# A change to a kernel

A Trainium2 kernel in raw Bass. Each change is traced through the code before it is run; then its result is given, and at the end why.

## The inputs

The reference program's inputs, by name, type and shape:

~~~text
x: float32 [12500, 256]
src: int32 [200000]
dst: int32 [200000]
L0_gnn_eps: float32 [1]
L0_gnn_W1: float32 [256, 512]
L0_gnn_b1: float32 [512]
L0_gnn_W2: float32 [512, 256]
L0_gnn_b2: float32 [256]
L0_gnn_gamma: float32 [256]
L0_gnn_beta: float32 [256]
L0_ffn_gate_w: float32 [256, 8]
L0_ffn_gate_b: float32 [8]
L0_ffn_w1: float32 [8, 256, 1024]
L0_ffn_b1: float32 [8, 1024]
L0_ffn_w2: float32 [8, 1024, 256]
L0_ffn_b2: float32 [8, 256]
~~~

## The kernel

This version passes the check below. Parts that the changes do not touch are left out, as marked.

~~~python
import itertools
import math
from contextlib import ExitStack
from dataclasses import dataclass
import numpy as np
import concourse.bass as bass
from concourse import mybir
ALU = mybir.AluOpType
ACT = mybir.ActivationFunctionType
AX = mybir.AxisListType
RMAX = bass.bass_isa.ReduceOp.max
F32 = mybir.dt.float32
# ... lines 13 to 16 left out
D = 256
# ... lines 18 to 25 left out
QT = 4
QN = QT * P
NQ = -(-N // QN)
# ... lines 29 to 64 left out
R5 = 5
# ... lines 66 to 96 left out
def closed_before(group):
    return max([0] + [QN * (q + 1) for q, (it, r) in AT.items() if it * RG + r <= group])
# ... lines 99 to 107 left out
def walk(engine, stages, count, ring):
# ... lines 109 to 114 left out
    with engine.Fori(1, count // ring - 1) as it:
        for j in range(ring):
            for stage, lag in stages:
                stage(it * ring + j - lag, (j - lag) % ring, it if j >= lag else it - 1)
    for s in range(count - ring, count + max(lag for _, lag in stages)):
        step(s)
def wait_count(engine, sem, value, register, step=1):
    if isinstance(value, int):
        engine.wait_ge(sem, value)
    else:
        engine.wait_ge(sem, register)
        engine.reg_add(register, register, step)
def counter(engine, name, start):
    register = engine.alloc_register(name)
    engine.reg_mov(register, start)
    return register
def at(q, n=1):
    return bass.ds(q * n, n)
def kernel_program(nc, x, src, dst, src_tail, dst_tail, eps, W1, b1, W2, b2, gamma, beta, gate_w, gate_b,
                   w1, xb1, w2, xb2, out):
    table = nc.dram_tensor("table", (P, NB, 2 * D), F16, kind="Internal").ap()
# ... lines 136 to 138 left out
    with ExitStack() as whole:
# ... lines 140 to 148 left out
        with ExitStack() as gnn:
            def hold(name, shape, dt):
                return gnn.enter_context(nc.sbuf_tensor(name, shape, dt))
            nodes = hold("nodes", [P, NQ, QT * D], F32)
# ... lines 153 to 155 left out
            with ExitStack() as edges:
# ... lines 157 to 159 left out
                plan = Plan(
                    cold=lend("cold", [P, NG * GT], F32), key=lend("key", [P, HT], F32), low=lend("low", [P, HT], F32),
# ... lines 162 to 172 left out
                with ExitStack() as signals:
                    norm = stage_norm(nc, signals, x, src, dst, src_tail, dst_tail, eps, b1, b2, gamma, beta, table,
                                      rows_of, targets, ident, epsc, nodes, plan, halves, w1f, w2f, W1s, W2s, b1s, b2s,
                                      gam, bet)
                    halves.taken = NG + HG
                    fixed = stage_edges(nc, norm, halves, table, rows_of, targets, buf, ident, nodes, plan, stats, w1f, w2f, W1, W2, W1s,
                                W2s, b1s, b2s)
            signals = whole.enter_context(ExitStack())
            route = stage_route(nc, signals, x, gate_w, gate_b, buf, out, ident, epsc, nodes, stats, gam, bet, w1, xb1, w2,
# ... lines 182 to 201 left out
        assert self.taken <= 4 * DK * F
        names = "abcd"[:len(shape)]
        return part.bitcast(dt).rearrange(f"p ({' '.join(names)}) -> p {' '.join(names)}",
                                          **dict(zip(names, shape)))
@dataclass
class Plan:
    cold: object
    key: object
    low: object
    words: object
    cols: object
    unit: object
    least: object
    above: object
    below: object
    upper: object
    lower: object
    general: object
    base: object
    iota: object
    ring: object
    selfs: object
    counts: object
@dataclass
class Norm:
    sync: object
    gpsimd: object
    scalar: object
    vector: object
# ... lines 231 to 236 stand in the diff
def flat32(tensor):
    return tensor[:, :, :].rearrange("p a b -> p (a b)")
def stage_norm(nc, signals, x, src, dst, src_tail, dst_tail, eps, b1, b2, gamma, beta, table, rows_of, targets,
               ident, epsc, nodes, plan, halves, w1f, w2f, W1s, W2s, b1s, b2s, gam, bet):
    with ExitStack() as ctx:
        def sb(name, shape, dt):
            return ctx.enter_context(nc.sbuf_tensor(name, shape, dt))
        def sem(name):
            return signals.enter_context(nc.semaphore(name))
        xin = flat32(plan.counts).bitcast(F32)[:, 0:R5 * QT * D].rearrange("p (r t d) -> p r t d", r=R5, t=QT)
        src_all = flat32(w1f).bitcast(I32)[:, 0:EP]
        dsti = flat32(w2f).bitcast(I32)[:, 0:EP]
        ranges_of = flat32(w1f).bitcast(I32)[:, EP:EP + NP]
        pair = halves.lend(F16, R5, QT, 2 * D)
        st = halves.lend(F32, R5, QT, 6)
        mv = halves.lend(F32, R5, QT, 2)
        sd = halves.lend(F32, R5, QT)
        off = halves.lend(F32, R5, QT)
        rsl = halves.lend(F32, R5, QT)
        row_no = halves.lend(I32, EP)
        epsl = sb("n_epsl", [P, 1], F32)
        epsb = sb("n_epsb", [P, 1], F32)
        ends = sb("n_ends", [P, 2 * NP + 2 * HT], F32)
        most = sb("n_most", [P, 2 * NP + 2 * HT], F32)
        rest = flat32(plan.counts).bitcast(F32)[:, R5 * QT * D:]
        kone = rest[:, 0:HT]
        block = rest[:, HT:HT + 2 * NP].bitcast(I32).rearrange("p (a n) -> p a n", a=2)
        block8 = rest[:, HT + 2 * NP:HT + 2 * NP + 2 * NG].rearrange("p (a n) -> p a n", a=2)
        hot_min = flat32(W2s)[:, 0:HT]
        bound = flat32(W2s)[:, HT:HT + NG]
        gmin = flat32(W1s)[:, 0:HG]
        gmini = flat32(W1s).bitcast(I32)[:, HG:2 * HG]
        spans = flat32(W1s)[:, 2 * HG:2 * HG + NG]
        spani = flat32(W1s).bitcast(I32)[:, 2 * HG + NG:2 * HG + 2 * NG]
        blocki = flat32(W2s).bitcast(I32)[:, HT + NG:HT + 3 * NG].rearrange("p (a g) -> p a g", a=2)
        high = block[:, 0, 0:HT]
        WRONGS = (HT - 1, HG, HT - 16, NG, NU, 1, SINGLE)
        wrong = [ends[:, sum(WRONGS[:i]):sum(WRONGS[:i + 1])] for i in range(len(WRONGS))]
        worst = sb("n_worst", [P, 1], F32)
        ok = sb("n_ok", [P, 1], F32)
        okm1 = sb("n_okm1", [P, 1], F32)
        place = sb("n_place", [P, 1], F32)
        first = sb("n_first", [P, NU], F32)
        turnf = sb("n_turnf", [P, NU], I32)
        s_x = [sem(f"n_x{j}") for j in range(R5)]
        s_tab = [sem(f"n_tab{j}") for j in range(R5)]
# ... lines 283 to 297 stand in the diff
                else:
                    sp.dma_start(xin[:, j, :, :],
# ... lines 300 to 316 stand in the diff
                    load(it * R5 + j, j, it)
            sp.wait_ge(s_dst, 32)
            sp.dma_start(targets, dsti).then_inc(s_kept, 16)
            sp.wait_ge(s_rows, 1)
            sp.dma_start(rows_of, row_no[:, :]).then_inc(s_kept, 16)
            for q in range(NQ - R5, NQ):
                store(q - R5, q % R5, q // R5 - 1)
                load(q, q % R5, q // R5)
            for q in range(NQ - R5, NQ):
                store(q, q % R5, q // R5)
            for j in range(R5):
                sp.wait_ge(s_tab[j], 16 * (NQ // R5))
            sp.wait_ge(s_kept, 32)
        def norm_gpsimd(pool):
            nc.gpsimd.memset(src_all[:, EFULL:EP], 0).then_inc(s_pad, 1)
            nc.gpsimd.memset(dsti[:, EFULL:EP], PAD_DST).then_inc(s_pad, 1)
            nc.gpsimd.memset(epsl[:, :], EPS / X_SCALE**2).then_inc(s_epsc, 1)
            nc.gpsimd.memset(epsc[:, :], EPS).then_inc(s_const, 1)
            nc.gpsimd.memset(ident[:, :], 0.0).then_inc(s_id, 1)
            for a, b, least in BOUNDS:
                nc.gpsimd.memset(bound[:, a:b], float(least)).then_inc(s_const, 1)
            nc.gpsimd.iota(place[:, :], pattern=[[0, 1]], base=0, channel_multiplier=1,
                           allow_small_or_imprecise_dtypes=True).then_inc(s_const, 1)
            nc.gpsimd.iota(plan.base[:, :], pattern=[[P, NB]], base=0, channel_multiplier=0,
                           allow_small_or_imprecise_dtypes=True).then_inc(s_const, 1)
            nc.gpsimd.iota(plan.iota[:, :], pattern=[[1, KEY]], base=0, channel_multiplier=0,
                           allow_small_or_imprecise_dtypes=True).then_inc(s_const, 1)
            for half in range(2):
                nc.gpsimd.iota(plan.ring[:, half * P:(half + 1) * P], pattern=[[1, P]], base=0,
                               channel_multiplier=0, allow_small_or_imprecise_dtypes=True).then_inc(s_const, 1)
# ... lines 347 to 354 stand in the diff
            with nc.allow_non_contiguous_dma(reason="small vectors"):
                for tile, vector in ((b1s, b1), (b2s, b2), (gam, gamma), (bet, beta)):
                    act.dma_start(tile[:, :], vector.rearrange("(c p) -> p c", p=P)).then_inc(s_w, 16)
            def std(q, j, rnd):
                act.wait_ge(s_var, q + 1)
                nc.scalar.activation(sd[:, j, :], mv[:, j, :, 1], ACT.Sqrt, scale=1.0 / X_SCALE**2,
# ... lines 361 to 373 stand in the diff
            normed = counter(act, "n_normed", R5)
            walk(act, [(std, 0), (parts, 1)], NQ, R5)
            act.wait_ge(s_w, 64)
        def norm_vector(dve):
            dve.wait_ge(s_eps, 16)
# ... lines 379 to 384 stand in the diff
                ins.then_inc(s_rng, 1)
                dve.wait_ge(s_rng, link[0])
            def also(ins):
                link[0] += 1
                ins.then_inc(s_rng, 1)
            def stat(q, j, rnd):
                if isinstance(q, int) and q == NQ - 1:
                    dve.wait_ge(s_x[j], 16 * rnd + 32)
                else:
                    dve.wait_ge(s_x[j], rnd * 16 + 16)
                for t in range(QT):
                    ins = nc.vector.bn_stats(st[:, j, t, :], xin[:, j, t, :])
                ins.then_inc(s_stat, 1)
                wait_count(dve, s_stat, q + 1, stat_seen)
                for t in range(QT):
                    ins = nc.vector.bn_aggr(mv[:, j, t, :], st[:, j, t, :])
                ins.then_inc(s_var, 1)
            def norm(q, j, rnd):
                dve.wait_ge(s_std, q + 1)
                nc.vector.reciprocal(rsl[:, j, :], sd[:, j, :]).then_inc(s_rst, 1)
# ... lines 405 to 413 stand in the diff
            def extremes():
                dve.wait_ge(s_dst, 32)
                also(nc.vector.tensor_copy(plan.cold[:, :], dsti[:, HT:EP]))
                then(nc.vector.tensor_copy(ends[:, hot_to], dsti[:, 0:HT]))
                for tiles, a, b in ((ends[:, hot_to], 0, HT // PT), (plan.cold[:, :], HT // PT, NP)):
                    by_four = tiles.rearrange("p (g t) -> p g t", t=PT)
                    also(nc.vector.tensor_reduce(ends[:, a:b], by_four, AX.X, ALU.min))
                    also(nc.vector.tensor_reduce(ends[:, NP + a:NP + b], by_four, AX.X, ALU.max))
                dve.wait_ge(s_rng, link[0])
                also(nc.vector.tensor_scalar(ends[:, 0:NP], ends[:, 0:NP], -1.0, None, ALU.mult))
                then(nc.vector.tensor_scalar(ends[:, hot_from], ends[:, hot_to], -1.0, None, ALU.mult))
                dve.sem_inc(s_ends, 1)
            def sources():
                dve.wait_ge(s_src, 32)
                then(nc.vector.tensor_scalar(row_no[:, :], src_all, 7, None, ALU.arith_shift_right))
                also(nc.vector.tensor_copy(high, row_no[:, 0:HT]))
                then(nc.vector.scalar_tensor_tensor(out=plan.low[:, :], in0=row_no[:, 0:HT], scalar=-float(P),
                                                    in1=src_all[:, 0:HT], op0=ALU.mult, op1=ALU.add))
                then(nc.vector.tensor_scalar(src_all, src_all, float(NB), None, ALU.mult))
                then(nc.vector.scalar_tensor_tensor(out=row_no[:, :], in0=row_no[:, :], scalar=1.0 - NB * P,
                                                    in1=src_all, op0=ALU.mult, op1=ALU.add))
                dve.sem_inc(s_rows, 1)
                then(nc.vector.scalar_tensor_tensor(out=kone, in0=high, scalar=float(TW), in1=ends[:, hot_to],
                                                    op0=ALU.mult, op1=ALU.add))
            def windows():
                dve.wait_ge(s_most, 1)
                dve.wait_ge(s_const, CONSTS)
                hot_max = most[:, hot_to]
                then(nc.vector.tensor_scalar(hot_min, most[:, hot_from], -1.0, None, ALU.mult))
# ... lines 443 to 445 left out
                also(nc.vector.tensor_tensor(wrong[0], hot_max[:, 0:HT - 1], hot_min[:, 1:HT], ALU.subtract))
                for t0, n, g, g0 in PHASES:
                    also(nc.vector.scalar_tensor_tensor(
                        out=wrong[1][:, g0:g0 + n // g], in0=hot_max[:, t0 + g - 1:t0 + n:g], scalar=-float(TW - 1),
                        in1=hot_min[:, t0:t0 + n:g], op0=ALU.add, op1=ALU.subtract))
                also(nc.vector.scalar_tensor_tensor(out=wrong[2], in0=hot_max[:, 0:HT - 16], scalar=1.0,
                                                    in1=hot_min[:, 16:HT], op0=ALU.add, op1=ALU.subtract))
                for u in range(NU):
                    also(nc.vector.scalar_tensor_tensor(
                        out=wrong[4][:, u:u + 1], in0=hot_max[:, FIRST[u + 1] - 1:FIRST[u + 1]],
                        scalar=-float(P - 1), in1=hot_min[:, FIRST[u]:FIRST[u] + 1], op0=ALU.add,
                        op1=ALU.subtract))
                also(nc.vector.tensor_scalar(wrong[5], hot_max[:, HT - 1:HT], float(HOT_END - 1), None, ALU.subtract))
# ... lines 459 to 464 left out
                also(nc.vector.tensor_scalar(okm1[:, :], ok[:, :], 1.0, None, ALU.subtract))
# ... lines 466 to 468 left out
            def words():
# ... lines 470 to 484 left out
                then(nc.vector.tensor_tensor(spani, block8[:, 1, :], plan.least[:, :], ALU.subtract))
# ... lines 486 to 496 left out
                then(nc.vector.tensor_scalar(spans, spans, float(IDLE), None, ALU.subtract))
                also(nc.vector.tensor_scalar(plan.words[:, :], spans, ok[:, 0:1], float(IDLE), ALU.mult, ALU.add))
                for u in range(NU):
                    also(nc.vector.tensor_scalar(first[:, u:u + 1], hot_min[:, FIRST[u]:FIRST[u] + 1],
                                                 ok[:, 0:1], None, ALU.mult))
                dve.wait_ge(s_rng, link[0])
                then(nc.vector.tensor_copy(plan.unit[:, :], first[:, :]))
                then(nc.vector.tensor_scalar(turnf[:, :], plan.unit[:, :], P - 1, None, ALU.bitwise_and))
                then(nc.vector.tensor_scalar(plan.upper[:, :], turnf[:, :], place[:, 0:1], 1.0 / X_SCALE, ALU.is_le,
                                             ALU.mult))
                also(nc.vector.tensor_scalar(plan.lower[:, :], plan.upper[:, :], -1.0, 1.0 / X_SCALE, ALU.mult,
                                             ALU.add))
            def columns():
                for t0, n, g, g0 in PHASES:
                    for i in range(g):
                        also(nc.vector.tensor_tensor(kone[:, t0 + i:t0 + n:g], kone[:, t0 + i:t0 + n:g],
                                                     gmin[:, g0:g0 + n // g], ALU.subtract))
                dve.wait_ge(s_rng, link[0])
                also(nc.vector.tensor_scalar(plan.key[:, :], kone, ok[:, 0:1], okm1[:, 0:1], ALU.mult, ALU.add))
                also(nc.vector.tensor_scalar(plan.cold[:, :], plan.cold[:, :], ok[:, 0:1], okm1[:, 0:1], ALU.mult,
                                             ALU.add))
            def ranges(q, j, rnd):
                if not isinstance(q, int):
                    return
                if q == 3:
                    extremes()
                if q == 4:
                    sources()
            walk(dve, [(stat, 0), (norm, 1), (low, 2), (ranges, 0)], NQ, R5)
            windows()
            words()
# ... lines 528 to 534 stand in the diff
        def sb(name, shape, dt):
            return ctx.enter_context(nc.sbuf_tensor(name, shape, dt))
        def psum(name, shape, dt):
            return ctx.enter_context(nc.psum_tensor(name, shape, dt))
        def sem(name):
            return ctx.enter_context(nc.semaphore(name))
        OR = 6
        BANKS = 4
        LAST = P * -(-(N - (NQ - 1) * QN) // P)
        ZR = 2
        ZEROS = NX * SLOTS // (P * ZR)
        COUNT_ZEROS = -(-HI * CW // (2 * ZR * ROW))
        OWN = 17
        part = flat32(w1f).bitcast(F16)[:, 0:2 * XK * 2 * D].rearrange("p (r k d) -> p r k d", r=2, k=XK)
        tall = flat32(w2f).bitcast(F16)[:, 0:OR * OH].rearrange("p (r c) -> p r c", r=OR)
        ranges_of = flat32(w1f).bitcast(I32)[:, EP:EP + NP]
        counts = plan.counts
        got = halves.lend(F16, RG, GT, 2 * D)
        idx = halves.lend(I32, 2, RG * GT)
        zero = halves.lend(F32, ZR * ROW)
        ends = list(itertools.accumulate((0, NX, NB, P // 2, P // 2)))
        assert ends[-1] <= ZR * ROW
        fixed = Fixed(zero[:, ends[0]:ends[1]], zero[:, ends[1]:ends[2]], zero[:, ends[2]:ends[3]].bitcast(F16),
                      zero[:, ends[3]:ends[4]].bitcast(F16))
        hot = halves.lend(F16, 2, GT, P)
        hT = sb("e_hT", [P, DK, QN], F32)
        some_rows = flat32(hT).bitcast(F16).rearrange("p (t d) -> p t d", t=PT)
        hrow = hT[:, :, :].rearrange("p k (t d) -> p (k t) d", d=D)
        mid = sb("e_mid", [P, H1C, QN], F32)
        rel = sb("e_rel", [P, 2, GT], F32)
# ... lines 565 to 586 left out
        blocks_of = nodes[:, :, :].rearrange("p q (t d) -> p (q t) d", d=D)
        def block_no(number):
            return at(nc.s_assert_within(number, 0, NB - 1, skip_runtime_bounds_check_because="stage_norm makes it"))
        def group_no(number):
            return at(nc.s_assert_within(number, 0, NG - 1, skip_runtime_bounds_check_because="an iteration's group"))
# ... lines 592 to 612 left out
        with nc.Block() as block:
            @block.sync
            def _(sp):
                norm.sync(sp)
# ... lines 617 to 621 left out
                sp.wait_ge(norm.s_plan, 1)
                with sp.If(general_rounds(sp) > 0):
                    with sp.Fori(0, general_rounds(sp)) as g:
                        sp.wait_ge(s_pfree, g + 1)
                        sp.dma_start(some[:, 0, :], rows_of[:, at(g, PT)]).then_inc(s_pin, 16)
                        sp.dma_start(some[:, 1, :], targets[:, at(g, PT)]).then_inc(s_pin, 16)
                def clear(n):
                    sp.dma_start(buf[at(n, P * ZR), :].rearrange("(p r) d -> p (r d)", p=P), zero[:, :]).then_inc(s_zeroed, 16)
# ... lines 630 to 647 left out
            def _(pool):
                norm.gpsimd(pool)
                pool.wait_ge(norm.s_kept, 32)
# ... lines 651 to 660 left out
                pinned = counter(pool, "pinned", 32)
                pool.wait_ge(norm.s_plan, 1)
                with pool.If(general_rounds(pool) > 0):
                    with pool.Fori(0, general_rounds(pool)):
# ... lines 665 to 671 left out
                done = counter(pool, "done", 2)
                free = counter(pool, "free", 1)
                have = [counter(pool, "have_even", 32), counter(pool, "have_odd", 16)]
                with pool.Fori(0, SINGLE // RG // 2):
# ... lines 676 to 682 left out
                with pool.Fori(0, (NG // RG - SINGLE // RG - 1) // 2):
# ... lines 684 to 705 left out
            def _(pe):
                turn = counter(pe, "turn", 1)
                pe.sem_inc(s_pfree, 1)
                pe.wait_ge(s_init, 1)
                pe.wait_ge(norm.s_plan, 1)
                pe.wait_ge(norm.s_id, 2)
                with pe.If(general_rounds(pe) > 0):
                    with pe.Fori(0, general_rounds(pe)) as g:
                        first, end_ = block_range(pe, pe.value_load(ranges_of[0:1, at(g)], min_val=0, max_val=1 << 14))
                        pe.wait_ge(s_pgot, g * (16 * PT) + 16 * PT)
                        with pe.Fori(first, end_):
# ... lines 717 to 742 left out
                def gathered(n, r):
                    word = pe.value_load(plan.words[0:1, at(n * RG + r)], min_val=0, max_val=1 << 21)
# ... lines 745 to 747 left out
                    with pe.Fori(0, left):
# ... lines 749 to 799 left out
                        for j in range(H1C):
                            ins = nc.tensor.matmul(up[:, c, 0:width], W2s[:, j, c * P:(c + 1) * P], mid[:, j, 0:width],
                                                   start=(j == 0), stop=(j == H1C - 1))
                    ins.then_inc(s_down, 1)
                def quad_steps(step):
                    if step in TURN_AT:
                        turn_rows(TURN_AT[step])
                    if step in UP_AT:
                        product_up(UP_AT[step])
                    if step in DOWN_AT:
                        product_down(DOWN_AT[step])
                pe.reg_mov(turn, SINGLE + 1)
                pe.wait_ge(s_w, 32)
                for n in range(NIT):
                    for r in range(RG):
                        for t in tiles_at(n, r):
                            count(t)
                        if n * RG + r < SINGLE:
                            gathered_once(n * RG + r)
                        elif n * RG + r < NG:
                            gathered(n, r)
                        for number in pieces_at(n, r):
                            piece(number)
                        quad_steps(n * RG + r)
                for step in LATE:
                    quad_steps(step)
                turn_rows(NQ - 1)
                product_up(NQ - 1, LAST)
                product_down(NQ - 1, LAST)
            @block.scalar
# ... lines 830 to 835 stand in the diff
                                         scale=plan.selfs[:, 0:1]).then_inc(s_own, 1)
                def blank(u):
                    if u == 0:
                        act.wait_ge(s_zero, 1)
                    else:
                        act.wait_ge(s_used, u * (MIX * RG * PIECES + 1) + 2)
                    all_counts = counts[:, :, :].rearrange("p k c -> p (k c)").bitcast(F32)
                    for i in range(COUNT_ZEROS):
                        a, b = i * ZR * ROW, min((i + 1) * ZR * ROW, HI * CW // 2)
                        nc.scalar.activation(all_counts[:, a:b], zero[:, 0:b - a], ACT.Identity).then_inc(s_blank, 1)
                def columns(q, width=QN):
                    k = ORDER.index(q)
                    act.wait_ge(s_turn, k + 1)
                    nc.scalar.activation(hT[:, :, 0:width], up[:, :, 0:width], ACT.Identity).then_inc(s_hT, 1)
                def hidden(q, width=QN):
                    k = ORDER.index(q)
                    for c in range(H1C):
                        act.wait_ge(s_up, k * H1C + (c + 1))
                        nc.scalar.activation(mid[:, c, 0:width], up[:, c % 2, 0:width], ACT.Relu,
                                             bias=b1s[:, c:c + 1]).then_inc(s_mid, 1)
                def results(q, width=QN):
                    k = ORDER.index(q)
                    act.wait_ge(s_down, k + 1)
                    for c in range(DK):
                        nc.scalar.activation(nodes[:, q, c * QN:c * QN + width], up[:, c, 0:width], ACT.Identity,
                                             bias=b2s[:, c:c + 1]).then_inc(s_h2, 1)
                def quad_steps(step):
                    if step in TURN_AT:
                        columns(TURN_AT[step])
                    if step in UP_AT:
                        hidden(UP_AT[step])
                    if step in DOWN_AT:
                        results(DOWN_AT[step])
                act.wait_ge(norm.s_plan, 1)
                act.dma_start(W1s[:, :, :], W1.rearrange("(k p) f -> p k f", p=P)).then_inc(s_w, 16)
                act.dma_start(W2s[:, :, :], W2.rearrange("(k p) f -> p k f", p=P)).then_inc(s_w, 16)
                blank(0)
                for n in range(NIT):
                    if n in SPREAD and SPREAD[n] + 1 < NU:
                        blank(SPREAD[n] + 1)
                    for r in range(RG):
                        quad_steps(n * RG + r)
                for step in LATE:
                    quad_steps(step)
                columns(NQ - 1, LAST)
                hidden(NQ - 1, LAST)
                results(NQ - 1, LAST)
            @block.vector
            def _(dve):
                norm.vector(dve)
                turn = counter(dve, "turn", 1)
# ... lines 887 to 892 stand in the diff
                dve.wait_ge(norm.s_kept, 32)
                dve.wait_ge(s_own, OWN)
                dve.wait_ge(s_own2, NQ - OWN)
                def one_hot(rows, number, place, tiles, s_made):
                    nc.vector.tensor_scalar(rel[:, place, 0:tiles], rows, plan.base[:, block_no(number)], None,
                                            ALU.subtract).then_inc(s_made, 1)
                    dve.wait_ge(s_made, turn)
                    for t in range(tiles):
                        ins = nc.vector.tensor_scalar(hot[:, place, t, :], plan.iota[:, 0:P], rel[:, place, t:t + 1], None,
                                                      ALU.is_equal)
                    return ins
                def add_sums(place, number):
                    row = blocks_of[:, block_no(number), :].rearrange("p a d -> p (a d)")
                    return nc.vector.scalar_tensor_tensor(out=row, in0=sums[:, place, 0:D], scalar=1.0 / X_SCALE,
                                                          in1=row, op0=ALU.mult, op1=ALU.add)
                dve.sem_inc(s_padd, 1)
                with dve.If(general_rounds(dve) > 0):
                    with dve.Fori(0, general_rounds(dve)) as g:
                        first, end_ = block_range(dve, dve.value_load(ranges_of[0:1, at(g)], min_val=0, max_val=1 << 14))
                        dve.wait_ge(s_pin, g * 32 + 32)
                        nc.vector.tensor_copy(somef[:, :], some[:, 1, :]).then_inc(s_flush, 1)
                        dve.wait_ge(s_flush, g + 1)
                        with dve.Fori(first, end_) as number:
                            one_hot(somef[:, :], dve.snap(number), 0, PT, s_prel).then_inc(s_phot, 1)
                            dve.wait_ge(s_psum, turn)
                            dve.wait_ge(s_padd, turn)
                            add_sums(0, dve.snap(number)).then_inc(s_padd, 1)
                            dve.reg_add(turn, turn, 1)
                    dve.wait_ge(s_padd, turn)
# ... lines 922 to 927 left out
                last_group = counter(dve, "last_group", SINGLE - 1)
# ... lines 929 to 936 left out
                def gathered_once(number):
                    place = (number + 1) % 2
                    nc.vector.tensor_scalar(rel[:, place, :], plan.cold[:, number * GT:(number + 1) * GT],
                                            plan.least[:, at(number)], None, ALU.subtract).then_inc(s_rel, 1)
                    word = dve.value_load(plan.words[0:1, at(number)], min_val=0, max_val=1 << 21)
# ... lines 942 to 949 left out
                    add_window(1 - place, at(max(number - 1, 0))).then_inc(s_add, 1)
                    dve.reg_mov(last, dve.snap(word % P))
                def gathered(n, r):
                    word = dve.value_load(plan.words[0:1, at(n * RG + r)], min_val=0, max_val=1 << 21)
# ... lines 954 to 956 left out
                    with dve.Fori(0, windows) as window:
                        place = dve.snap(dve.snap(turn) % 2)
                        nc.vector.tensor_scalar(rel[:, place, :], plan.cold[:, at(n * RG + r, GT)],
                                                plan.least[:, at(n * RG + r)], plan.base[:, block_no(dve.snap(window))],
                                                ALU.subtract, ALU.subtract).then_inc(s_rel, 1)
# ... lines 962 to 976 left out
                def one_hots(t):
# ... lines 978 to 980 left out
                    nc.vector.tensor_scalar(tall[:, t % OR, KEY:OH], plan.iota[:, 0:P], plan.low[:, t:t + 1], None,
# ... lines 982 to 1017 left out
                def measure(q, width=QN):
                    dve.wait_ge(s_h2, ORDER.index(q) * DK + DK)
                    for c in range(DK):
                        nc.vector.bn_stats(stats[:, c, q * 6:q * 6 + 6], nodes[:, q, c * QN:c * QN + width])
                def rows(q, turns):
# ... lines 1023 to 1026 left out
                    nc.vector.tensor_scalar(hrow.rearrange("p t d -> p (t d)"), nodes[:, q, :], 1.0, None,
                                            ALU.mult).then_inc(s_hrow, 1)
                for n in range(NIT):
                    if n in MIXED and MIXED[n][1] == 0:
                        fold(MIXED[n][0])
                    for r in range(RG):
# ... lines 1033 to 1043 left out
                        if step in TURN_AT:
                            rows(TURN_AT[step], step + 2 if n * RG < SINGLE else turn)
# ... lines 1046 to 1048 left out
                for step in LATE:
                    if step in TURN_AT:
                        rows(TURN_AT[step], turn)
                rows(NQ - 1, turn)
# ... lines 1053 to 1069 left out
def load_expert(sp, nc, w1, xb1, w2, w1f, w2f, b1f, e, signal):
    sp.dma_start(w1f[:, :, :], w1[at(e), :, :].rearrange("a (k p) f -> p (a k) f", p=P)).then_inc(signal, 16)
    sp.dma_start(w2f[:, :, :], w2[at(e), :, :].rearrange("a (k p) d -> p (a k) d", p=P)).then_inc(signal, 16)
    with nc.allow_non_contiguous_dma(reason="small vector"):
        sp.dma_start(b1f[:, :], xb1[at(e), :].rearrange("a (c p) -> p (a c)", p=P)).then_inc(signal, 16)
def stage_route(nc, signals, x, gate_w, gate_b, buf, out, ident, epsc, nodes, stats, gam, bet, w1, xb1, w2, w1f, w2f,
                b1f, halves, fixed):
    with ExitStack() as ctx:
# ... lines 1078 to 1081 left out
        def sem(name):
            return signals.enter_context(nc.semaphore(name))
# ... lines 1084 to 1092 left out
        xin = sb("r_xin", [P, R5, QT, D], F32)
# ... lines 1094 to 1131 left out
        def route_sync(sp):
# ... lines 1133 to 1135 left out
            def load(q, j, rnd):
                if not (isinstance(rnd, int) and rnd == 0):
                    sp.wait_ge(s_x2, q - R5 + 1)
                if isinstance(q, int) and q == NQ - 1:
                    sp.dma_start(xin[:, j, 0, :], x[q * QN:q * QN + P, :]).then_inc(s_x[j], 16)
                    sp.dma_start(xin[0:N - q * QN - P, j, 1, :], x[q * QN + P:N, :]).then_inc(s_x[j], 16)
                else:
                    sp.dma_start(xin[:, j, :, :],
                                 x[at(q, QN), :].rearrange("(t p) d -> p t d", p=P)).then_inc(s_x[j], 16)
            def store(q, j, rnd):
# ... lines 1146 to 1149 left out
                else:
                    sp.dma_start(out[at(q, QN), :].rearrange("(t p) d -> p t d", p=P),
                                 row[:, j, :, 0:D]).then_inc(s_out[j], 16)
            walk(sp, [(load, 0), (store, 3)], NQ, R5)
# ... lines 1154 to 1220 left out
        def route_scalar(act):
# ... lines 1222 to 1224 left out
            def norm(q, j, rnd):
                if not (isinstance(q, int) and q == 0):
                    act.wait_ge(s_turn, q)
                for k in range(DK):
                    ins = nc.scalar.activation(
                        hbn[:, k, :], nodes[:, at(q), k * QN:(k + 1) * QN].rearrange("p a b -> p (a b)"),
                        ACT.Identity, bias=shift[:, k:k + 1], scale=scale[:, k:k + 1])
                ins.then_inc(s_hbn, 1)
            def rows(q, j, rnd):
# ... lines 1234 to 1243 left out
            def columns(q, j, rnd):
# ... lines 1245 to 1248 left out
                nc.scalar.activation(row[:, j, :, D + 2], node1[:, at(q, QT)], ACT.Identity).then_inc(s_col, 1)
            walk(act, [(columns, 3), (rows, 2), (norm, 0), (std, 1)], NQ, R5)
# ... lines 1251 to 1253 left out
        def route_vector(dve):
# ... lines 1255 to 1264 left out
            nc.vector.tensor_tensor(shift[:, :], bet[:, :], ms[:, :], ALU.subtract).then_inc(s_bn, 1)
# ... lines 1266 to 1274 left out
            stat_seen = counter(dve, "r_stat_seen", R5)
            def add(q, j, rnd):
# ... lines 1277 to 1284 left out
                nc.vector.tensor_tensor(row[:, j, :, 0:D], turned[:, :, :], xin[:, j, :, :],
# ... lines 1286 to 1294 left out
            def norm(q, j, rnd):
# ... lines 1296 to 1312 left out
            def route(q, j, rnd):
# ... lines 1314 to 1328 left out
                picked(q, 3, nc.vector.tensor_tensor(row[:, j, :, D + 4:ROW], lg[:, :, :],
                                                     mx[:, :].unsqueeze(2).broadcast_to((P, QT, NX)), ALU.subtract))
# ... lines 1331 to 1350 left out
                if before:
                    placed(p, 5)
                    nc.vector.tensor_tensor(slots[:, i, :], slot2[:, :], offset[:, at(p, QT)],
# ... lines 1354 to 1357 left out
            def last_slots(p, i):
# ... lines 1359 to 1370 left out
                nc.vector.tensor_tensor(slots[:, i, :], slot2[:, :], offset[:, at(p, QT)],
                                        ALU.add).then_inc(s_slot, 1)
            walk(dve, [(add, 1), (route, 3), (norm, 1)], NQ, R5)
# ... lines 1374 to 1386 left out
            nc.vector.scalar_tensor_tensor(out=halves.w1l[:, 0, :, :], in0=w1f[:, :, :], scalar=W_SCALE,
                                           in1=halves.w1h[:, 0, :, :], op0=ALU.mult, op1=ALU.subtract)
            nc.vector.scalar_tensor_tensor(out=halves.w2l[:, 0, :, :], in0=w2f[:, :, :], scalar=W_SCALE,
                                           in1=halves.w2h[:, 0, :, :], op0=ALU.mult, op1=ALU.subtract).then_inc(s_split, 1)
        return Route(route_sync, route_gpsimd, route_tensor, route_scalar, route_vector, s_out, s_scat, s_whi, s_split,
                     s_tiles)
def stage_experts(nc, route, buf, w1, xb1, w2, xb2, out, ident, w1f, w2f, b1f, halves):
    with ExitStack() as ctx:
# ... lines 1395 to 1398 left out
        def sem(name):
            return ctx.enter_context(nc.semaphore(name))
# ... lines 1401 to 1438 left out
        def tile_counts(engine):
            word = engine.alloc_register("round_word")
            engine.wait_ge(s_tiles, 3)
            def take(s, j, rnd):
                if j == 0:
                    engine.reg_mov(word, engine.value_load(words[0:1, at(rnd)], min_val=0, max_val=1023))
# ... lines 1445 to 1459 left out
        with nc.Block() as block:
            @block.sync
            def _(sp):
# ... lines 1463 to 1475 left out
                def bias(e, h):
                    sp.dma_start(b2s[:, h, :], xb2[at(e), :].broadcast_to((P, D))).then_inc(s_w, 16)
                def load(s, j, rnd):
                    if not (isinstance(s, int) and s < RW):
                        sp.wait_ge(s_res, s - RW + 1)
                    sp.dma_start(row[:, j, :, :],
                                 buf[at(s, QN), :].rearrange("(t p) d -> p t d", p=P)).then_inc(s_row[j], 16)
                bias(0, 0)
                walk(sp, [(load, 0), (weights, 3)], NS, R8)
            @block.gpsimd
            def _(pool):
                route.gpsimd(pool)
                ready = counter(pool, "x_ready", R8 + 1 - 3)
# ... lines 1489 to 1492 left out
                def low_hidden(s, j, rnd):
                    def work():
                        if not (isinstance(s, int) and s < 2):
                            pool.wait_ge(s_down, s - 1)
                        for c in range(FC):
                            pool.wait_ge(s_mid, s * FC + c + 1)
                            nc.gpsimd.tensor_tensor(midl[:, j % 2, c, :], midf[:, c % MB, :], midh[:, j % 2, c, :],
                                                    ALU.subtract).then_inc(s_mlo, 1)
# ... lines 1501 to 1524 left out
                sent_now = counter(pool, "x_sent_now", 16)
# ... lines 1526 to 1529 left out
            def _(pe):
# ... lines 1531 to 1563 left out
                def product_down(s, j, rnd):
                    h = j // SG
                    def work(tiles):
# ... lines 1567 to 1569 left out
                        for t in range(tiles):
                            rows = slice(t * P, (t + 1) * P)
                            passes = [(m, w, k) for k in range(FC)
                                      for m, w in ((midh, w2h), (midh, w2l), (midl, w2h))]
                            for n, (m, w, k) in enumerate(passes):
                                ins = nc.tensor.matmul(down[:, t, :], m[:, j % 2, k, rows], w[:, h, k, :],
# ... lines 1576 to 1632 left out
            def _(dve):
# ... lines 1634 to 1636 left out
                def norm(s, j, rnd):
# ... lines 1638 to 1649 left out
                def low_weights(e, h):
                    dve.wait_ge(s_whi, e + 1)
                    nc.vector.tensor_scalar(b1s[:, h, :], b1f[:, :], MID_SCALE, None, ALU.mult)
                    nc.vector.scalar_tensor_tensor(out=w1l[:, h, :, :], in0=w1f[:, :, :], scalar=W_SCALE,
                                                   in1=w1h[:, h, :, :], op0=ALU.mult, op1=ALU.subtract)
                    nc.vector.scalar_tensor_tensor(out=w2l[:, h, :, :], in0=w2f[:, :, :], scalar=W_SCALE,
                                                   in1=w2h[:, h, :, :], op0=ALU.mult, op1=ALU.subtract
                                                   ).then_inc(s_split, 1)
                def low_columns(s, j, rnd):
                    dve.wait_ge(s_xT, s + 1)
                    nc.vector.scalar_tensor_tensor(out=xTl[:, j % 2, :, :], in0=turned[:, :, :], scalar=X_SCALE,
                                                   in1=xTh[:, j % 2, :, :], op0=ALU.mult, op1=ALU.subtract
# ... lines 1662 to 1673 left out
                guard_seen = counter(dve, "x_guard_seen", (R8 - 3) * 7 + 6)
# ... lines 1675 to 1708 left out
                walk(dve, [(take, 0), (norm, 0), (meta, 0), (split, 4), (finish, 3), (low_columns, 0)], NS, R8)
# ... lines 1710 to 1725 left out
    ins, aps = {}, {}
# ... lines 1727 to 1733 left out
~~~

## The check

Each version is built for the chip and then run in the instruction-level simulator with its race detector on. The run must end, and the outputs must be finite and agree with the reference within bounds. A version can fail by a data race, a semaphore race, a deadlock, NaN or inf, wrong values, a read of memory that it has not written, or a refusal by the build. The simulator fills memory that was never written with NaN and refuses most reads of bytes that still belong to an earlier tile.

## Change 1, to the kernel above

~~~diff
--- before.py
+++ after.py
@@ -231,6 +231,7 @@
     s_tab: object
     s_kept: object
     s_lo: object
+    s_lofirst: object
     s_self: object
     s_plan: object
     s_id: object
@@ -283,15 +284,19 @@
         s_pad, s_src, s_dst, s_w, s_eps = sem("n_pad"), sem("n_src"), sem("n_dst"), sem("n_w"), sem("n_eps_in")
         s_self, s_epsc, s_const, s_id = sem("n_self"), sem("n_epsc"), sem("n_const"), sem("n_id")
         s_stat, s_var, s_std, s_rst, s_xn = sem("n_stat"), sem("n_var"), sem("n_std"), sem("n_rst"), sem("n_xn")
-        s_hi, s_lo = sem("n_hi"), sem("n_lo")
+        s_hi, s_lo, s_first, s_lofirst = sem("n_hi"), sem("n_lo"), sem("n_first_s"), sem("n_lofirst")
         s_ends, s_most, s_rng, s_rows, s_kept = sem("n_ends_s"), sem("n_most_s"), sem("n_rng"), sem("n_rows"), sem("n_kept")
         s_plan = sem("n_plan")
+        LOW = 3
+        def by_vector(j):
+            return 1 + j % 2
         def quad_rows(q):
             return nodes[:, at(q), :].rearrange("p a (t d) -> p (a t) d", d=D)
         def norm_sync(sp):
             def load(q, j, rnd):
                 if not (isinstance(rnd, int) and rnd == 0):
                     sp.wait_ge(s_xn, q - R5 + 1)
+                    sp.wait_ge(s_first, q - R5 + 1)
                 if isinstance(q, int) and q == NQ - 1:
                     sp.dma_start(xin[:, j, 0, :], x[q * QN:q * QN + P, :]).then_inc(s_x[j], 16)
                     sp.dma_start(xin[0:N - q * QN - P, j, 1, :], x[q * QN + P:N, :]).then_inc(s_x[j], 16)
@@ -300,17 +305,18 @@
                                  x[at(q, QN), :].rearrange("(t p) d -> p t d", p=P)).then_inc(s_x[j], 16)
             def store(q, j, rnd):
                 sp.wait_ge(s_lo, q + 1)
+                sp.wait_ge(s_lofirst, q + 1)
                 sp.dma_start(table[:, at(q, QT), :], pair[:, j, :, :]).then_inc(s_tab[j], 16)
             sp.dma_start(epsb[:, :], eps.unsqueeze(0).broadcast_to((P, 1))).then_inc(s_eps, 16)
-            for q in range(2):
+            for q in range(3):
                 load(q, q, 0)
             sp.wait_ge(s_pad, 2)
             sp.dma_start(dsti[:, 0:EFULL], dst).then_inc(s_dst, 16)
             sp.dma_start(dsti[0:ETAIL, EFULL:EFULL + 1], dst_tail).then_inc(s_dst, 16)
+            load(3, 3, 0)
             sp.dma_start(src_all[:, 0:EFULL], src).then_inc(s_src, 16)
             sp.dma_start(src_all[0:ETAIL, EFULL:EFULL + 1], src_tail).then_inc(s_src, 16)
-            for q in range(2, R5):
-                load(q, q, 0)
+            load(4, 4, 0)
             for it in range(1, NQ // R5 - 1):
                 for j in range(R5):
                     store(it * R5 + j - R5, j, it - 1)
@@ -347,8 +353,18 @@
             pool.wait_ge(s_id, 1)
             nc.gpsimd.affine_select(out=ident[:, :], in_=ident[:, :], compare_op=ALU.not_equal, fill=1.0,
                                     base=0, pattern=[[-1, P]], channel_multiplier=1).then_inc(s_id, 1)
+            def low(q, j, rnd):
+                pool.wait_ge(s_hi, q + 1)
+                rows = quad_rows(q).rearrange("p t d -> p (t d)")[:, 0:LOW * D].rearrange("p (t d) -> p t d", d=D)
+                nc.gpsimd.tensor_tensor(pair[:, j, 0:LOW, D:2 * D], rows, pair[:, j, 0:LOW, 0:D],
+                                        ALU.subtract).then_inc(s_lofirst, 1)
+            for q in range(R5):
+                low(q, q, 0)
             pool.wait_ge(s_ends, 1)
             nc.gpsimd.partition_all_reduce(most[:, :], ends[:, :], P, RMAX).then_inc(s_most, 1)
+            with pool.Fori(1, NQ // R5) as it:
+                for j in range(R5):
+                    low(it * R5 + j, j, it)
             pool.wait_ge(s_self, 1)
             pool.wait_ge(s_id, 2)
         def norm_scalar(act):
@@ -361,13 +377,14 @@
                                      bias=epsl[:, 0:1]).then_inc(s_std, 1)
             def parts(q, j, rnd):
                 act.wait_ge(s_rst, q * 2 + 2)
-                for t in range(QT):
+                for t in range(by_vector(j), QT):
                     ins = nc.scalar.activation(nodes[:, at(q), t * D:(t + 1) * D].rearrange("p a d -> p (a d)"),
                                                xin[:, j, t, :], ACT.Identity,
                                                bias=off[:, j, t:t + 1], scale=rsl[:, j, t:t + 1])
                 ins.then_inc(s_xn, 1)
                 if not (isinstance(rnd, int) and rnd == 0):
                     act.wait_ge(s_tab[j], rnd * 16)
+                act.wait_ge(s_first, q + 1)
                 wait_count(act, s_xn, q + 1, normed)
                 nc.scalar.activation(pair[:, j, :, 0:D], quad_rows(q), ACT.Identity).then_inc(s_hi, 1)
             act.wait_ge(s_epsc, 1)
@@ -379,6 +396,7 @@
             nc.vector.tensor_scalar(plan.selfs[:, :], epsb[:, :], 1.0, 1.0 / X_SCALE, ALU.add,
                                     ALU.mult).then_inc(s_self, 1)
             stat_seen = counter(dve, "n_stat_seen", R5 + 1)
+            scaled = counter(dve, "n_scaled", 2 * R5)
             link = [0]
             def then(ins):
                 link[0] += 1
@@ -405,9 +423,16 @@
                 dve.wait_ge(s_rst, q * 2 + 1)
                 nc.vector.scalar_tensor_tensor(out=off[:, j, :], in0=mv[:, j, :, 0], scalar=-1.0,
                                                in1=rsl[:, j, :], op0=ALU.mult, op1=ALU.mult).then_inc(s_rst, 1)
+                wait_count(dve, s_rst, q * 2 + 2, scaled, 2)
+                for t in range(by_vector(j)):
+                    ins = nc.vector.tensor_scalar(nodes[:, at(q), t * D:(t + 1) * D].rearrange("p a d -> p (a d)"),
+                                                  xin[:, j, t, :], rsl[:, j, t:t + 1], off[:, j, t:t + 1],
+                                                  ALU.mult, ALU.add)
+                ins.then_inc(s_first, 1)
             def low(q, j, rnd):
                 dve.wait_ge(s_hi, q + 1)
-                nc.vector.tensor_tensor(pair[:, j, :, D:2 * D], quad_rows(q), pair[:, j, :, 0:D],
+                rows = quad_rows(q).rearrange("p t d -> p (t d)")[:, LOW * D:QT * D].rearrange("p (t d) -> p t d", d=D)
+                nc.vector.tensor_tensor(pair[:, j, LOW:QT, D:2 * D], rows, pair[:, j, LOW:QT, 0:D],
                                         ALU.subtract).then_inc(s_lo, 1)
             HOTS = 2 * NP
             hot_to, hot_from = slice(HOTS, HOTS + HT), slice(HOTS + HT, HOTS + 2 * HT)
@@ -528,7 +553,7 @@
             columns()
             dve.wait_ge(s_rng, link[0])
             dve.sem_inc(s_plan, 1)
-        return Norm(norm_sync, norm_gpsimd, norm_scalar, norm_vector, s_tab, s_kept, s_lo, s_self, s_plan, s_id)
+        return Norm(norm_sync, norm_gpsimd, norm_scalar, norm_vector, s_tab, s_kept, s_lo, s_lofirst, s_self, s_plan, s_id)
 def stage_edges(nc, norm, halves, table, rows_of, targets, buf, ident, nodes, plan, stats, w1f, w2f, W1, W2, W1s, W2s, b1s,
                 b2s):
     with ExitStack() as ctx:
@@ -830,6 +855,7 @@
             def _(act):
                 norm.scalar(act)
                 act.wait_ge(norm.s_lo, NQ)
+                act.wait_ge(norm.s_lofirst, NQ)
                 act.wait_ge(norm.s_self, 1)
                 for q in range(OWN):
                     nc.scalar.activation(nodes[:, q, :], nodes[:, q, :], ACT.Identity,
@@ -887,6 +913,7 @@
                 last = counter(dve, "last", 0)
                 nc.vector.memset(sums[:, :, :], 0.0).then_inc(s_init, 1)
                 dve.wait_ge(s_init, 1)
+                dve.wait_ge(norm.s_lofirst, NQ)
                 for q in range(OWN, NQ):
                     nc.vector.tensor_scalar(nodes[:, q, :], nodes[:, q, :], plan.selfs[:, 0:1], None,
                                             ALU.mult).then_inc(s_own2, 1)
~~~

### Trace

1. Hunks in order.
 - `Norm` gains `s_lofirst`, between `s_lo` and `s_self`.
 - Semaphores `n_first_s` and `n_lofirst`; `LOW = 3`; `by_vector(j)` is 1 or 2. `load` also waits on `s_first`.
 - `store` also waits on `s_lofirst`. The first loads are reordered around the `dst` and `src` loads.
 - Pool gains `low`: tiles 0..2 of the low half of `pair`, five calls, then a loop after `partition_all_reduce`.
 - ACT `parts` starts at tile `by_vector(j)` and waits on `s_first`.
 - DVE gains the counter `scaled`, new `tensor_scalar` writes to `nodes`, and a `low` cut down to tile 3.
 - The return carries the new semaphore; ACT and DVE in `stage_edges` wait `s_lofirst >= NQ`.

2. Dataclass order. Fields run `s_tab, s_kept, s_lo, s_lofirst, s_self, s_plan, s_id`; the return passes exactly that order. Semaphore name `n_first_s` does not repeat the tensor name `n_first`. Closed.

3. Tile coverage. For j=0,2,4 `by_vector` is 1: DVE writes tile 0, ACT 1..3. For j=1,3 it is 2: DVE writes 0..1, ACT 2..3. All four are written once, and neither loop is empty, so `ins` is bound. For the low half, Pool writes 0..2 and DVE 3. The slice `0:768` regroups to [P,3,256], and `768:1024` to [P,1,256]; they match the `pair` slices.

4. Does `scaled` start correctly? `norm` has lag 1, so the first looped call, `it=1, j=0`, has q=4 and needs `q * 2 + 2` = 10. The start is `2 * R5` = 10 and the step 2. The next call, q=5, needs 12, and the register holds 12. A middle trip, it=2, j=0, is q=9: 20 is needed, and 10 + 5·2 = 20. Calls with integer q use the immediate. The count agrees.

5. Are the new scalars fresh on DVE? The Trainium skill's VectorE page warns that a same-engine read-after-write needs a semaphore. `rsl` is covered by `dve.wait_ge(s_rst, q * 2 + 1)`, and `off` by the new wait for `q * 2 + 2`. Each increment is on the producing instruction. Two fp32 [P,1] scalars share a dtype, and input and output are SBUF. Closed.

6. Can the last increment in each new loop stand for the earlier ones? `s_first` is on the last of one or two DVE instructions; the PSUM page calls the VectorE and ScalarE queues strict FIFO, and updates fire on completion. ACT also waits `s_xn >= q+1` before its high copy reads tiles. Thus the high copy, after `act.wait_ge(s_first, q + 1)`, sees both writers' tiles.

7. Reuse of `xin[:, j]`. Load of q=5 overwrites slot 0. Its readers for q=0 are `bn_stats`, the new DVE `tensor_scalar`, and ACT. SP waits `s_xn >= 1` and `s_first >= 1`; the statistics precede `s_first` on DVE, which also waited on their count. At q=NQ-1 the waits are NQ-5, still for the same slot's previous user. The unloaded tiles of the last quad hold the data of q=NQ-6, and the new read there is of tile 0 only, which is loaded, so it is not of unwritten bytes. Closed.

8. Pool reads and writes for q=0. It waits `s_hi >= 1`; that increment follows ACT's waits on `s_first` and `s_xn`, so `nodes` tiles 0..2 and the high half are complete. For q=5, slot 0, ACT's high copy had waited `s_tab[0] >= 16`, meaning the store of q=0 landed; Pool's write follows through `s_hi >= 6`. The store itself waits on both `s_lo` and `s_lofirst`, so ACT cannot overwrite the high half while Pool still reads it. Pool's loop runs `it` = 1 to NQ//R5 − 1, and with the five first calls this covers NQ quads if NQ is a multiple of 5, which the final `16 * (NQ // R5)` waits and `store(q, q % R5, ...)` require.

9. Is `s_lofirst` safe across the eight Q7 cores? The GPSIMD page states that completion joins all cores, while consecutive instructions do not synchronise cores. The waits here are on the instruction's semaphore, and `low` reads nothing another Pool instruction wrote. Inputs fp32 and fp16 with fp16 output have a form already in `low_hidden` (`midf`, `midh`); no operand is PSUM.

10. Suspicion of deadlock: does Pool block on `s_ends` while `store(5)` needs it? Pool first needs `s_hi` up to 5. Parts(4) on ACT runs at step 5, needs DVE `norm(4)` at DVE step 5, and that step's `stat(5)` needs load 5. SP reaches load 5 after `store(0)`, which needs `s_lo` 1 (DVE step 2) and `s_lofirst` 1 (Pool after `s_hi` 1). None needs Pool beyond low(0). DVE `extremes` at step 3 needs only `s_dst` 32, from DMAs issued after `s_pad` 2, which Pool raises first. `s_ends` thus precedes step 5. Pool then reduces and takes low(5), so `store(5)`, hence load 10, can move. DVE's wait for `s_most` sits in `windows()`, after the walk. Closed with no cycle.

11. Steady state: ACT parts(q) waits for the store of q-5, which needs DVE low(q-5) at DVE step q-3, and Pool low(q-5), which needs only `s_hi` q-4. ACT's new wait for `s_first` q+1 is met in DVE `norm(q)`, which needs `s_std` q+1, raised by ACT one step earlier. DVE low(q) at step q+2 follows. At the tail, Pool finishes q=NQ-1 from `s_hi` NQ without waiting on SP. Closed.

12. Reordered loads. Loads 0, 1, 2, `dst`, 3, `src`, 4: each of five slots is loaded once, with integer `rnd` 0 and no wait. Sources at step 4 waits `s_src` 32, independent of load 4. Closed.

13. Scaling `nodes` in place. Pool's last read of `nodes` precedes `s_lofirst` NQ; ACT waits for it before q<17, DVE before q≥17. ACT high-copy reads are covered for DVE by `s_hi` in its `low`. Without these waits Pool's read would race with the in-place multiply; both are present.

14. The `halves` region is lent again as `got`, `idx`, `zero`, `hot`. `hot` is written after DVE's `s_lofirst` wait. The filling of `zero` lies in left-out lines, so its order cannot be checked; ACT is past the low halves once it has waited for `s_lo` and `s_lofirst` at `NQ`.

15. Values: DVE computes x·rsl+off in fp32, the same affine as ACT; Pool's subtraction is the same residual. Added resources are two semaphores and one DVE register, with no new SBUF. The register totals are not printed.

16. Weighing: no fault was met. The riskiest access is Pool's read of `nodes` against the later in-place scaling, closed by `dve.wait_ge(norm.s_lofirst, NQ)` and its ACT twin; the riskiest progress question is the reduction in the middle of Pool's stream, closed by `extremes` needing only `s_dst`. The forecast is a pass.

Verdict before the run: it passes the check (chance of passing: 85 in 100).

### Result

The version passed the check. It also gave the right result on a Trainium2 chip.

## Why change 1 passed

A near version failed with a data race:

~~~text
RaceCondition: Single-core race (core 0)
WRITE(nodes) without proper synchronization with prior op READ(nodes) which is Pool instruction #66, but this WRITE is only synchronized with Pool instructions through #64.
Prior Instruction I-827 :  PL TensorTensor out=[dt.float16@halves_set+1006:[[16384, 128], [512, 3], [1, 256]]] in=[dt.float32@nodes_set:R[Pool_tmp_832][[25600, 128], [1, 768]], dt.float16@halves_set+750:[[16384, 128], [512, 3], [1, 256]]] op=AluOpType.subtract  update:S[n_lofirst]++1
[cut]
~~~

From that version to this one:

~~~diff
--- before.py
+++ after.py
@@ -232,4 +232,5 @@
     s_kept: object
     s_lo: object
+    s_lofirst: object
     s_self: object
     s_plan: object
@@ -553,5 +554,5 @@
             dve.wait_ge(s_rng, link[0])
             dve.sem_inc(s_plan, 1)
-        return Norm(norm_sync, norm_gpsimd, norm_scalar, norm_vector, s_tab, s_kept, s_lo, s_self, s_plan, s_id)
+        return Norm(norm_sync, norm_gpsimd, norm_scalar, norm_vector, s_tab, s_kept, s_lo, s_lofirst, s_self, s_plan, s_id)
 def stage_edges(nc, norm, halves, table, rows_of, targets, buf, ident, nodes, plan, stats, w1f, w2f, W1, W2, W1s, W2s, b1s,
                 b2s):
@@ -855,4 +856,5 @@
                 norm.scalar(act)
                 act.wait_ge(norm.s_lo, NQ)
+                act.wait_ge(norm.s_lofirst, NQ)
                 act.wait_ge(norm.s_self, 1)
                 for q in range(OWN):
@@ -912,4 +914,5 @@
                 nc.vector.memset(sums[:, :, :], 0.0).then_inc(s_init, 1)
                 dve.wait_ge(s_init, 1)
+                dve.wait_ge(norm.s_lofirst, NQ)
                 for q in range(OWN, NQ):
                     nc.vector.tensor_scalar(nodes[:, q, :], nodes[:, q, :], plan.selfs[:, 0:1], None,
~~~

The riskiest place is the new Pool read of `nodes` in `low`, set against the later in-place scaling of `nodes` by `plan.selfs`. Before the change the low half was made on DVE alone, so ACT's `act.wait_ge(norm.s_lo, NQ)` covered every reader, and DVE's own scaling came after its own reads, behind `dve.wait_ge(s_init, 1)`, a wait on a later DVE instruction. Now Pool reads tiles 0 to 2 of each quad and reports through `.then_inc(s_lofirst, 1)`, so `s_lo` does not cover all of its reads.

The near version lacks the two waits on `norm.s_lofirst`, and the field of `Norm` that carries the semaphore to them. Its message names a WRITE(nodes) against the Pool `TensorTensor` subtract that updates `n_lofirst`; its input of 768 fp32 elements is `LOW * D`. The write was synchronized only through Pool instruction #64, and the read is #66. The printed part of the message does not name the writing instruction; likely it is one of the two scaling loops, since only they gained a wait.

Here `act.wait_ge(norm.s_lofirst, NQ)` and `dve.wait_ge(norm.s_lofirst, NQ)` stand before those loops. Pool makes five calls and then five per trip, NQ increments in all, so the waits are met after the last read. The rule, that engines are ordered only through semaphores, is in the Trainium skill's architecture page.

The trace in hindsight. Step 13 decided it: it names the in-place multiply and both waits that the near version lacks. Step 11 says `s_std` is "raised by ACT one step earlier", and the walks run `(std, 0)` on ACT and `(norm, 1)` on DVE; ACT raises it at step q, DVE uses it at step q+1, so that holds. In step 10, "Parts(4) on ACT runs at step 5" also holds by lag 1. One step is false in a detail: step 15 counts "one DVE register" as the only added register, but the new `pool.Fori(1, NQ // R5)` takes Pool registers too, as `R[Pool_tmp_832]` in the message shows; the verdict does not turn on it.

Step 14 rested on left-out lines for `zero`; the pass settles that doubt for the simulator, as it does step 15's unprinted register total for the build. Step 8 inferred from the closing waits that NQ is a multiple of 5.

To carry over. When part of a read moves to another engine with its own semaphore, find every later overwrite of that buffer, in later stages too, and check that each is ordered, by its own wait or through another engine's, after the new semaphore's count for the reads of the bytes it overwrites.
